# A change to a kernel

A Trainium2 kernel in raw Bass. Each change is traced through the code before it is run; then its result is given, and at the end why.

## The inputs

From the reference program:

~~~python
kernel_name = 'mk_macaron_d1_jaxref_r8_58b2b0'
~~~

The reference program's inputs, by name, type and shape:

~~~text
L0_attn_x: float32 [32, 256, 128]
L0_attn_Wq: float32 [128, 128]
L0_attn_bq: float32 [128]
L0_attn_Wk: float32 [128, 128]
L0_attn_bk: float32 [128]
L0_attn_Wv: float32 [128, 128]
L0_attn_bv: float32 [128]
L0_attn_gamma: float32 [128]
L0_attn_beta: float32 [128]
L0_ffn_k0: bool [256, 512]
L0_ffn_k1: bool [512, 512]
L0_ffn_k2: bool [512, 128]
L0_ffn_s0: float32 []
L0_ffn_s1: float32 []
L0_ffn_s2: float32 []
~~~

## The kernel

This version passes the check below. Parts that the changes do not touch are left out, as marked.

~~~python
import numpy as np
from contextlib import ExitStack
import concourse.bass as bass
from concourse import mybir
from concourse.alu_op_type import AluOpType as ALU
F32 = mybir.dt.float32
F16 = mybir.dt.float16
U8 = mybir.dt.uint8
ACT = mybir.ActivationFunctionType
AX = mybir.AxisListType
RMAX = bass.bass_isa.ReduceOp.max
P = 128
SEQ = 256
TILE = 512
TT = TILE // P
HEADS, HD = 16, 8
GROUPS, LANES = 4, 4
ROWS = 32
PARTS = 3
SLOTS = PARTS + 1
CTX_ROWS = ROWS // 2
V_COLS = ROWS + CTX_ROWS
UNITS = 32
PAIRS = UNITS // 2
HALF = 16
HB = 8
MAXES = HB // 2
HIDDEN = 512
KC = HIDDEN // P
EPS = 1e-5
XN_SCALE = 2.0 ** 8
W0_UNIT = 0.5
W1_UNIT = 2.0 ** -8
Q_MAX = 2.0 ** 13
M_UNIT = 2.0 ** -14
FFN_OUT = 0.5 * 2 * 2 / (XN_SCALE * W0_UNIT / 2 * W1_UNIT)
PIECES = 16
PACE_ZERO = {5 + piece: piece for piece in range(PIECES)}
PACE_ALONE = {8 + piece * 23 // 15: piece for piece in range(PIECES)}
PACE_LAST = {3 + piece: piece for piece in range(PIECES)}
MISC = [("CT0", 7), ("LNT", 9), ("Q", 12), ("K", 14), ("CT1", 23), ("V", 29)]
AT = dict(MISC)
AT_ZERO = {"LNT": 2, "Q": 4, "K": 6, "V": 8}
AT_OWN_LAST = {"CT0": 7, "CT1": 19}
AT_LAST = {"CT0": 3, "CT1": 9}
AT_CONTEXT = {0: (0, 1), 3: (2,), 4: (3,), 16: (4, 5), 19: (6,), 20: (7,)}
AT_CONTEXT_EARLY = {0: (0, 1), 3: (2,), 5: (3,), 7: (4,), 8: (5,), 13: (6,), 16: (7,)}
AT_CONTEXT_OWN = (21, 25, 29)
AT_CONTEXT_LAST = (0, 3, 5, 7, 8)
AT_MAX = (10, 19, 26, 3)
AT_MAX_EARLY = (10, 17, 25, 2)
PREP_USES = ("LNT", "Q", "K", "V")
Z_USES = 10
Q_SPREADS = PARTS + 1
SPREADS = Q_SPREADS + PARTS
SPREADS_FIRST = 4
PROBS = 6
WARM_UP = 16
AT_STATS_A, AT_STATS_B, AT_STATS_PREP = (3, 6), (23, 27), (19, 26)
AT_STATS_A_ALONE, AT_STATS_B_ZERO, AT_STATS_PREP_ZERO = (3, 4), (28, 29), (25, 31)
AT_STATS_NEXT_A, AT_STATS_NEXT_A_LAST = 27, 15
AT_STATS_TAIL, AT_STATS_TAIL_EARLY, AT_STATS_TAIL_LAST = (11, 28), (11, 22), (8, 11)
FFN_IN = {2: 0, 3: 1, 4: 2, 5: 3}
FFN_MID = tuple((6 + n, 2 * n, 2 * n + 2) for n in range(8))
FFN_MID_DONE = {7: 0, 9: 1, 11: 2, 13: 3}
FFN_OUT_AT = {14: (0, 1), 15: (2, 3)}
FFN_RESIDUAL = 15
class Iteration:
    def __init__(self, t, par, cur=True, prev=True, prep=True, ffn_a=None, ffn_b=None,
                 next_a=None, next_b=None, misc_base=None, pace=None, own_contexts=False):
        self.t, self.par, self.cur, self.prev, self.prep = t, par, cur, prev, prep
        self.ffn_a, self.ffn_b = ffn_a, ffn_b
        self.pace = pace
        self.next_a, self.next_b = next_a, next_b
        self.own_contexts = own_contexts
        self.stats_a = cur and ffn_a is not None
        names = [n for n, _ in MISC if
                 (n in PREP_USES and prep) or (n in ("CT0", "CT1") and prev)]
        self.misc = {n: misc_base + i for i, n in enumerate(names)}
def macaron_layer(nc, x, wq, bq, wk, bk, wv, bv, gamma, beta, k0, k1, k2, s0, s1, s2, out):
    tokens = x.shape[0] * x.shape[1]
    TILES = tokens // TILE
    x_flat = x.rearrange("n s d -> (n s d)")
    out_flat = out.rearrange("n s d -> (n s d)")
    with ExitStack() as ctx:
        def sb(name, shape, dt=F32):
            return ctx.enter_context(nc.sbuf_tensor(name, shape, dt))
        def bank(name):
            return ctx.enter_context(nc.psum_tensor(name, [P, TILE], F32))
        def sem(name):
            return ctx.enter_context(nc.semaphore(name))
        ident = sb("ident", [P, P])
        ident16 = sb("ident16", [P, P], F16)
        lane_order = sb("lane_order", [P, P])
        k0_raw = sb("k0_raw", [P, 2, HIDDEN], U8)
        k1_raw = sb("k1_raw", [P, KC, HIDDEN], U8)
        k2_raw = sb("k2_raw", [P, KC, P], U8)
        w0 = sb("w0", [P, HIDDEN], F16)
        w0_diff = sb("w0_diff", [P, HIDDEN], F16)
        w1 = sb("w1", [P, KC, HIDDEN], F16)
        w2 = sb("w2", [P, KC, P], F16)
        s_raw = sb("s_raw", [P, 3])
        s_sign = sb("s_sign", [P, 2])
        s_tmp = sb("s_tmp", [P, 4])
        w0_scale = sb("w0_scale", [P, 1])
        w1_scale = sb("w1_scale", [P, 2])
        ffn_scale = sb("ffn_scale", [P, 1])
        w_raw = sb("w_raw", [P, 3, P])
        w_sq = sb("w_sq", [P, 3, P])
        w_fit = sb("w_fit", [P, 3, P])
        b_raw = sb("b_raw", [P, 3])
        b_abs = sb("b_abs", [P, 3])
        b_fit = sb("b_fit", [P, 3])
        w_norm = sb("w_norm", [P, 3])
        w_bound = sb("w_bound", [P, 3])
        w_most = sb("w_most", [P, 3])
        w_inv = sb("w_inv", [P, 3])
        w_factor = sb("w_factor", [P, 3])
        score_tmp = sb("score_tmp", [P, 1])
        score_scale = sb("score_scale", [P, 1])
        v_unscale = sb("v_unscale", [P, 1])
        wt_hi = sb("wt_hi", [P, 3, P], F16)
        wt_lo = sb("wt_lo", [P, 3, P], F16)
        gamma_b = sb("gamma_b", [P, P])
        beta_b = sb("beta_b", [P, P])
        bv_b = sb("bv_b", [P, P])
        minus_half = sb("minus_half", [P, TT])
        plus_half = sb("plus_half", [P, 3])
        eps = sb("eps", [P, TT])
        x0 = sb("x0", [P, TT, P])
        x1 = [sb(f"x1_{i}", [P, TT, P]) for i in range(2)]
        x2 = [sb(f"x2_{i}", [P, TT, P]) for i in range(2)]
        x3 = sb("x3", [P, TT, P])
        ffn_bn = sb("ffn_bn", [P, TT, 6])
        ffn_mv = sb("ffn_mv", [P, TT, 2])
        ffn_xc = sb("ffn_xc", [P, TT, P])
        ffn_ve = sb("ffn_ve", [P, TT])
        ffn_rs = sb("ffn_rs", [P, TT])
        ffn_xn = sb("ffn_xn", [P, TT, P])
        ffn_hi = sb("ffn_hi", [P, 9, TILE], F16)
        ffn_lo = sb("ffn_lo", [P, 9, TILE], F16)
        att_bn = sb("att_bn", [P, TT, 6])
        att_mv = sb("att_mv", [P, TT, 2])
        att_xc = sb("att_xc", [P, TT, P])
        att_ve = sb("att_ve", [P, TT])
        att_rs = sb("att_rs", [P, TT])
        att_xn = [sb(f"att_xn{i}", [P, TT, P]) for i in range(2)]
        att_hi = sb("att_hi", [P, TILE], F16)
        att_lo = sb("att_lo", [P, TILE], F16)
        qk_hi = [sb(f"{n}_hi", [P, TILE], F16) for n in "qk"]
        qk_lo = [sb(f"{n}_lo", [P, TILE], F16) for n in "qk"]
        q_rows = [sb(f"q_rows{i}", [P, GROUPS, TILE], F16) for i in range(2)]
        k_rows = [sb(f"k_rows{i}", [P, GROUPS, TILE], F16) for i in range(2)]
        v_cols = [sb(f"v_cols{i}", [P, TT, HEADS, V_COLS]) for i in range(2)]
# ... lines 155 to 157 left out
        max_parts = sb("max_parts", [P, 2 * LANES, 2, 2], F16)
        max_rows = sb("max_rows", [4 * LANES, SEQ], F16)
        no_max = sb("no_max", [P, TILE], F16)
        probs = [sb(f"probs{i}", [P, LANES, TILE]) for i in range(PROBS)]
        ctx_t = sb("ctx_t", [P, GROUPS, SEQ])
        den = sb("den", [P, 2, HEADS])
        ctx_n = sb("ctx_n", [P, 2, P])
# ... lines 165 to 173 left out
        x1_beta = [sb(f"x1_beta{i}", [P, TT, P]) for i in range(2)]
        ps_z = [bank(f"ps_z{i}") for i in range(2)]
        ps_s = ctx.enter_context(nc.psum_tensor("ps_s", [P, 2, TILE], F32))
        ps_t = ctx.enter_context(nc.psum_tensor("ps_t", [P, 2, TILE], F32))
        ps_c = bank("ps_c")
        ps_m = bank("ps_m")
        s_ffn_in = sem("ffn_params_loaded")
# ... lines 181 to 193 left out
        f_bn, f_mv, f_rs, f_xn = sem("ffn_bn_done"), sem("ffn_mv_done"), sem("ffn_rstd_steps"), sem("ffn_xn_done")
        z_full, z_hi, z_free = sem("z_full"), sem("z_hi_made"), sem("z_free")
        a_bn, a_mv, a_rs, a_xn = sem("att_bn_done"), sem("att_mv_done"), sem("att_rstd_steps"), sem("att_xn_done")
        m_full, m_hi, m_free = sem("misc_full"), sem("misc_hi_made"), sem("misc_free")
        mt_full, mt_free = sem("max_transposed"), sem("max_copied")
        s_spread = sem("rows_spread")
        s_full, s_max = sem("scores_full"), sem("max_done")
        s_mscaled = sem("max_scaled")
        s_mparts = sem("max_parts_made")
        s_mrows = sem("max_rows_placed")
# ... lines 204 to 211 left out
        T = TILES
        def first_ffn(tile):
            return tile if tile <= 3 else 2 * tile - 4
        def second_ffn(tile):
            return 2 * tile + 5 if tile <= T - 5 else T + tile
        def full(t, r):
            return Iteration(t, r, ffn_a=second_ffn(t - 2), ffn_b=first_ffn(t + 2),
                             next_b=first_ffn(t + 3) if t + 3 < T else None, misc_base=6 * t + 2)
        head = [Iteration(0, 0, prev=False, ffn_b=2, next_b=3, misc_base=4, pace=PACE_ZERO),
                Iteration(1, 1, ffn_b=3, next_b=4, misc_base=8)]
        LOOP_FROM, LOOP_TO = 2, TILES - 2
        tail = [Iteration(T - 2, 0, ffn_a=second_ffn(T - 4), misc_base=6 * (T - 2) + 2, pace=PACE_ALONE),
                Iteration(T - 1, 1, prep=False, ffn_a=second_ffn(T - 3), next_a=second_ffn(T - 2),
                          misc_base=6 * (T - 1) + 2, pace=PACE_ALONE, own_contexts=True),
                Iteration(T, 0, cur=False, prep=False, ffn_a=second_ffn(T - 2),
                          next_a=second_ffn(T - 1), misc_base=6 * (T - 1) + 4, pace=PACE_LAST)]
        LAST_FFN = second_ffn(T - 1)
        assert LAST_FFN == 2 * T - 1
        assert (LOOP_TO - LOOP_FROM) % 2 == 0 and LOOP_FROM % 2 == 0
        def run(eng, steps):
            for it in head:
                steps(it)
            for t in range(LOOP_FROM, LOOP_TO):
                steps(full(t, t % 2))
            for it in tail:
                steps(it)
        CONST_IDENT, CONST_NORM = 4, 10
        SETD_W0, SETD_FFN, SETD_SQUARES, SETD_BOUND, SETD_FIT, SETD_ALL = 7, 11, 13, 15, 19, 24
        AT_WT, AT_WT_HI, AT_WT_LO = 11, 12, 13
        FIRST = {3: "LNT", 4: "Q", 5: "K", 6: "V"}
        def at(it, name):
            if not it.cur:
                return AT_LAST[name]
            if it.own_contexts:
                return AT_OWN_LAST[name]
            return (AT if it.prev else AT_ZERO)[name]
        def at_max(it):
            return AT_MAX_EARLY if it.own_contexts else AT_MAX
        def at_max_last(it):
            return at_max(it)[3] if it.cur else 1
        def at_tails(it):
            return (AT_STATS_TAIL_LAST if not it.cur else AT_STATS_TAIL_EARLY if it.own_contexts
                    else AT_STATS_TAIL)
        def at_stats_a(it):
            return AT_STATS_A_ALONE if it.pace else AT_STATS_A
        def at_stats_b(it):
            return AT_STATS_B if it.prev else AT_STATS_B_ZERO
        def at_stats_prep(it):
            return AT_STATS_PREP if it.prev else AT_STATS_PREP_ZERO
        def ffn_work(it, s):
            if it.pace:
                f = it.ffn_b if it.ffn_a is None else it.ffn_a
                return [(f, it.ffn_b is None, it.pace[s])] if s in it.pace else []
            if 0 <= s < HALF and it.ffn_b is not None:
                return [(it.ffn_b, False, s)]
            if s >= HALF and it.ffn_a is not None:
                return [(it.ffn_a, True, s - HALF)]
            return []
        def softmax_pairs(it, s):
            if not it.cur:
                return it.t - 1, 1 - it.par, (HALF // 2 + s,) if s < HALF // 2 else ()
            if s % 2:
                return it.t, it.par, ()
            if s < HALF:
                return it.t - 1, 1 - it.par, ((s + HALF) // 2,) if it.prev else ()
            return it.t, it.par, ((s - HALF) // 2,)
        def contexts(it, s):
            if not it.cur:
                return it.t - 1, 1 - it.par, (AT_CONTEXT_LAST.index(s) + 3,) if s in AT_CONTEXT_LAST else ()
            if it.own_contexts and s in AT_CONTEXT_OWN:
                return it.t, it.par, (AT_CONTEXT_OWN.index(s),)
            when = AT_CONTEXT_EARLY if it.own_contexts else AT_CONTEXT
            return it.t - 1, 1 - it.par, when.get(s, ()) if it.prev else ()
        def pair_of(p):
            return p // (PAIRS // 2), p // 2 % GROUPS, 2 * (p % 2)
        def softmax_lane(p):
            return 2 - 2 * (p % 2)
        def at_least(eng, s, n):
            if not isinstance(n, int) or n > 0:
                eng.wait_ge(s, n)
        block = ctx.enter_context(nc.Block())
        @block.sync
        def _(sp):
            def start_of(t):
                return t * (TILE * P) if isinstance(t, int) else sp.snap(t * (TILE * P))
            def tile_rows(flat, start):
                return flat[bass.ds(start, TILE * P)].rearrange("(b p a d) -> p b a d", b=2, p=P, a=2)
            def load_x(start):
                sp.dma_start(x0[:].rearrange("p (b a) d -> p b a d", b=2), tile_rows(x_flat, start)).then_inc(s_x0, 16)
            def store_x3(start):
                sp.dma_start(tile_rows(out_flat, start), x3[:].rearrange("p (b a) d -> p b a d", b=2)).then_inc(s_out, 16)
            def spread(par, lo, hi):
                for n in range(lo, hi):
                    if n < Q_SPREADS:
                        src = (qk_hi[0], qk_hi[0], qk_lo[0], no_max)[n]
                        sp.dma_start(q_rows[par][n::SLOTS, :, :], src[:]).then_inc(s_spread, 16)
                    else:
                        part = n - Q_SPREADS
                        sp.dma_start(k_rows[par][part::SLOTS, :, :],
                                     (qk_lo if part == 1 else qk_hi)[1][:]).then_inc(s_spread, 16)
            def place_max(t, par, hb):
                sp.wait_ge(mt_free, 4 * t + hb + 1)
                b, g0 = hb // 2, 2 * (hb % 2)
                sp.dma_start(q_rows[par][PARTS::ROWS // 2, g0:g0 + 2, b * SEQ:(b + 1) * SEQ],
                             max_rows[:]).then_inc(s_mrows, 16)
            load_x(start_of(0))
# ... lines 318 to 326 left out
            for dst, src in ((gamma_b, gamma), (beta_b, beta), (bv_b, bv)):
                sp.dma_start(dst[:], src.partition_broadcast(P)).then_inc(s_norm_in, 16)
            sp.wait_ge(z_free, Z_USES)
            load_x(start_of(2))
            sp.wait_ge(m_free, 2)
# ... lines 332 to 334 left out
            def steps(it):
                t, par = it.t, it.par
                if t - 1 >= 2:
                    start = start_of(t - 3)
                    sp.wait_ge(z_free, Z_USES * (second_ffn(t - 3) + 1))
                    store_x3(start)
                if it.prev:
                    place_max(t - 1, 1 - par, 3)
                if it.cur and it.prev:
                    place_max(t, par, 0)
                if not it.prev:
                    sp.wait_ge(m_free, it.misc["K"] + 1)
                    spread(1 - par, 0, SPREADS)
                    place_max(t, par, 0)
                if it.next_b is not None:
                    start = start_of(t + 3)
                    sp.wait_ge(z_free, Z_USES * (it.ffn_b + 1))
                    load_x(start)
                if it.prep and it.prev:
                    sp.wait_ge(m_free, it.misc["K"] + 1)
                    sp.wait_ge(t_full, PAIRS * t + 1)
                    spread(1 - par, 0, SPREADS_FIRST)
                if it.cur:
                    place_max(t, par, 1)
                if it.prep and it.prev:
                    spread(1 - par, SPREADS_FIRST, SPREADS)
                if it.cur:
                    place_max(t, par, 2)
                if not it.cur:
                    start = start_of(t - 2)
                    sp.wait_ge(z_free, Z_USES * (it.ffn_a + 1))
                    store_x3(start)
            run(sp, steps)
            sp.wait_ge(z_free, Z_USES * (LAST_FFN + 1))
            store_x3(start_of(TILES - 1))
            sp.wait_ge(s_out, 16 * TILES)
        @block.gpsimd
        def _(pool):
            g = nc.gpsimd
            g.memset(ident[:], 0.0).then_inc(s_const, 1)
            g.memset(ident16[:], 0.0).then_inc(s_const, 1)
            pool.wait_ge(s_const, 2)
            for m in (ident, ident16):
                g.affine_select(out=m[:], in_=m[:], compare_op=ALU.not_equal, fill=1.0, base=0,
                                pattern=[[-1, P]], channel_multiplier=1).then_inc(s_const, 1)
# ... lines 380 to 390 left out
            def normalize(dst, src, mv, xc, ve, rs, n, steps_done, k, done):
                shape = [P, n, P]
                g.tensor_tensor(ve[:], mv[:, :, 1], eps[:, 0:n], ALU.add).then_inc(steps_done, 1)
                g.tensor_tensor(xc[:], src, mv[:, :, 0:1].broadcast_to(shape), ALU.subtract)
                pool.wait_ge(steps_done, k + 1)
                g.tensor_tensor(rs[:], ve[:], minus_half[:, 0:n], ALU.pow).then_inc(steps_done, 1)
                pool.wait_ge(steps_done, k + 2)
                g.tensor_tensor(dst, xc[:], rs[:].unsqueeze(2).broadcast_to(shape), ALU.mult).then_inc(done, 1)
            def ffn_norm(f, src):
                at_least(pool, z_full, Z_USES * f - (Z_USES - 1))
                pool.wait_ge(f_mv, f + 1)
                normalize(ffn_xn[:], src[:], ffn_mv, ffn_xc, ffn_ve, ffn_rs, TT, f_rs, 2 * f, f_xn)
            def att_norm(t, par):
                pool.wait_ge(a_mv, t + 1)
                normalize(att_xn[par][:], x1[par][:], att_mv, att_xc, att_ve, att_rs, TT, a_rs, 2 * t, a_xn)
            def split_max(t, hb):
                n = 4 * t + hb
                pool.wait_ge(s_max, MAXES * (n + 1))
                at_least(pool, mt_full, n)
                g.tensor_tensor(max_scaled[:], row_max[hb % 2][:], max_unit[:], ALU.mult)
                g.tensor_tensor(max_parts[:, :, 0, :], row_max[hb % 2][:], max_unit[:], ALU.mult).then_inc(s_mscaled, 1)
                pool.wait_ge(s_mscaled, n + 1)
                g.tensor_tensor(max_parts[:, :, 1, :], max_scaled[:], max_parts[:, :, 0, :],
                                ALU.subtract).then_inc(s_mparts, 1)
            def tail_y(t, b, par, use):
                pool.wait_ge(s_base, t + 1)
                pool.wait_ge(m_free, use + 1)
                g.tensor_tensor(att_y[:], ctx_n[:], xn_bv[par][:, 2 * b:2 * b + 2, :], ALU.add).then_inc(s_y, 1)
            def tail_norm(t, b, par):
                n = 2 * t + b
                pool.wait_ge(t_mv, n + 1)
                normalize(tail_n[:], att_y[:], tail_mv, tail_xc, tail_ve, tail_rs, 2, t_rs, 2 * n, t_n)
                pool.wait_ge(t_n, 2 * n + 1)
                g.tensor_tensor(tail_g[:], tail_n[:], gamma_b[:].unsqueeze(1).broadcast_to([P, 2, P]),
                                ALU.mult).then_inc(t_n, 1)
                pool.wait_ge(t_n, 2 * n + 2)
                g.tensor_tensor(x2[par][:, 2 * b:2 * b + 2, :], tail_g[:], x1_beta[par][:, 2 * b:2 * b + 2, :],
                                ALU.add).then_inc(s_x2, 1)
            def tail_base(t, par):
                at_least(pool, s_x2, 2 * (t - 1))
                g.tensor_tensor(x1_beta[par][:], x1[par][:], beta_b[:].unsqueeze(1).broadcast_to([P, TT, P]), ALU.add)
                g.tensor_tensor(xn_bv[par][:], att_xn[par][:], bv_b[:].unsqueeze(1).broadcast_to([P, TT, P]),
                                ALU.add).then_inc(s_base, 1)
            pool.wait_ge(s_const, CONST_NORM)
# ... lines 435 to 446 left out
            def steps(it):
                t, par = it.t, it.par
                if it.prev:
                    split_max(t - 1, 3)
                alone = it.pace and it.stats_a
                if alone:
                    ffn_norm(it.ffn_a, x2[par])
                if it.prep:
                    att_norm(t + 1, 1 - par)
                if not it.prev:
                    ffn_norm(it.ffn_b, x0)
                if it.cur:
                    tail_base(t, par)
                if it.stats_a and not alone:
                    ffn_norm(it.ffn_a, x2[par])
                if it.cur:
                    split_max(t, 0)
                if it.prev:
                    tail_y(t - 1, 0, 1 - par, it.misc["CT0"])
                    tail_norm(t - 1, 0, 1 - par)
                if it.cur:
                    split_max(t, 1)
                    if not it.own_contexts:
                        split_max(t, 2)
                if it.prev:
                    tail_y(t - 1, 1, 1 - par, it.misc["CT1"])
                if it.next_b is not None:
                    ffn_norm(it.next_b, x0)
                if it.prev:
                    tail_norm(t - 1, 1, 1 - par)
                if it.own_contexts:
                    split_max(t, 2)
                if it.next_a is not None:
                    ffn_norm(it.next_a, x2[1 - par])
            run(pool, steps)
        @block.tensor
        def _(pe):
            def bank_of(use):
                return ps_z[use % 2]
            def ffn_transpose(f):
                at_least(pe, z_free, Z_USES * f - 1)
                pe.wait_ge(f_xn, f + 1)
                for i in range(TT):
                    last = pe.transpose(bank_of(0)[:, i * P:(i + 1) * P], ffn_xn[:, i, :], ident[:])
                last.then_inc(z_full, 1)
            def ffn_in(f, m):
                pe.wait_ge(z_free, Z_USES * f + 1 + max(0, m - 1))
                o = bank_of(1 + m)
                pe.matmul(o[:], w0[:, m * P:(m + 1) * P], ffn_hi[:, 0, :], start=True, stop=False)
                pe.matmul(o[:], w0[:, m * P:(m + 1) * P], ffn_lo[:, 0, :], start=False, stop=True).then_inc(z_full, 1)
            def ffn_mid(f, n):
                m, k = n // KC, n % KC
                o = bank_of(5 + m)
                pe.wait_ge(z_free, Z_USES * f + max(2 + k, 4 + m))
                w = w1[:, k, m * P:(m + 1) * P]
                pe.matmul(o[:], w, ffn_hi[:, 1 + k, :], start=(k == 0), stop=False)
                last = pe.matmul(o[:], w, ffn_lo[:, 1 + k, :], start=False, stop=(k == KC - 1))
                if k == KC - 1:
                    last.then_inc(z_full, 1)
            def ffn_out(f, i, k):
                o = bank_of(9)[:, i * P:(i + 1) * P]
                if i == 0:
                    pe.wait_ge(z_free, Z_USES * f + max(6 + k, 8))
                pe.matmul(o, ffn_hi[:, 5 + k, i * P:(i + 1) * P], w2[:, k, :], start=(i == 0 and k == 0),
                          stop=False)
                last = pe.matmul(o, ffn_lo[:, 5 + k, i * P:(i + 1) * P], w2[:, k, :], start=False,
                                 stop=(i == TT - 1 and k == KC - 1))
                if i == TT - 1 and k == KC - 1:
                    last.then_inc(z_full, 1)
            def ffn_piece(f, s):
                if s == 0:
                    ffn_transpose(f)
                elif s in FFN_IN:
                    ffn_in(f, FFN_IN[s])
                for at, lo, hi in FFN_MID:
                    if s == at:
                        for n in range(lo, hi):
                            ffn_mid(f, n)
                for k in FFN_OUT_AT.get(s, ()):
                    for i in range(TT):
                        ffn_out(f, i, k)
            pairs_done, uses_done, last_max = [0], [0], {"c": 0, "m": 0}
            def misc_wait(use):
                at_least(pe, m_free, use)
                at_least(pe, mt_free, last_max["m"])
                uses_done[0] = use + 1
            def att_transpose(t, par, use):
                misc_wait(use)
                pe.wait_ge(a_xn, t + 1)
                for i in range(TT):
                    last = pe.transpose(ps_m[:, i * P:(i + 1) * P], att_xn[par][:, i, :], ident[:])
                last.then_inc(m_full, 1)
            def project(w, use):
                misc_wait(use)
                n = 0
                for ww in (wt_hi, wt_lo):
                    for xx in (att_hi, att_lo):
                        last = pe.matmul(ps_m[:], ww[:, w, :], xx[:], start=(n == 0), stop=(n == 3))
                        n += 1
                last.then_inc(m_full, 1)
            def project_v(use):
                misc_wait(use)
                for i in range(TT):
                    n = 0
                    for xx in (att_hi, att_lo):
                        for ww in (wt_hi, wt_lo):
                            last = pe.matmul(ps_m[:, i * P:(i + 1) * P], xx[:, i * P:(i + 1) * P], ww[:, 2, :],
                                             start=(n == 0), stop=(n == 3))
                            n += 1
                last.then_inc(m_full, 1)
            def scores_wait(t, p):
                n = PAIRS * t + p
                if p == 0:
                    pe.wait_ge(s_spread, 16 * SPREADS * (t + 1))
                at_least(pe, s_max, n)
            def scores(par, p, i, a):
                b, g, j = pair_of(p)
                r = slice(ROWS * (j + i), ROWS * (j + i + 1))
                c = b * SEQ + a * P
                return pe.matmul(ps_s[:, i, a * SEQ:(a + 1) * SEQ], q_rows[par][r, g, c:c + P],
                                 k_rows[par][r, g, b * SEQ:(b + 1) * SEQ], start=True, stop=True)
            def shifted_wait(t, p):
                if p % (HB // 2) == 0:
                    pe.wait_ge(s_mrows, 16 * (4 * t + p // (HB // 2) + 1))
                at_least(pe, s_exp, PAIRS * t + p)
            def shifted(par, p, i, a):
                b, g, _ = pair_of(p)
                j = softmax_lane(p) + i
                r = slice(ROWS * j, ROWS * (j + 1))
                c = b * SEQ + a * P
                return pe.matmul(ps_t[:, i, a * SEQ:(a + 1) * SEQ], k_rows[par][r, g, c:c + P],
                                 q_rows[par][r, g, b * SEQ:(b + 1) * SEQ], start=True, stop=True)
            def lanes(it, s):
                tile, parity, pairs = softmax_pairs(it, s)
                first = it.cur and s % 2 == 0
                if first:
                    scores_wait(it.t, s // 2)
                for p in pairs:
                    shifted_wait(tile, p)
                for a in range(2):
                    for i in range(2):
                        if first:
                            last = scores(it.par, s // 2, i, a)
                            if (a, i) == (1, 1):
                                last.then_inc(s_full, 1)
                    for i in range(2):
                        for p in pairs:
                            last = shifted(parity, p, i, a)
                            if (a, i) == (1, 1):
                                last.then_inc(t_full, 1)
            def context(t, par, grp):
                b, g = grp // GROUPS, grp % GROUPS
                n = 2 * GROUPS * t + grp
                pe.wait_ge(s_exp, 2 * n + 2)
                if g % 2 == 0:
                    at_least(pe, c_free, pairs_done[0])
                    at_least(pe, mt_free, last_max["c"])
                for a in range(2):
                    v = v_cols[par][:, 2 * b + a].rearrange("p h c -> p (h c)")
                    for j in range(LANES):
                        col = V_COLS * (2 * LANES * (g // 2) + 2 * j + g % 2) - CTX_ROWS * (g % 2)
                        last = pe.matmul(ps_c[ROWS * j:ROWS * (j + 1), 0:SEQ], v[:, col:col + ROWS],
                                         probs[n % PROBS][:, j, a * SEQ:(a + 1) * SEQ],
                                         start=(a == 0 and g % 2 == 0), stop=(a == 1 and g % 2 == 1))
                last.then_inc(c_full, 1)
                pairs_done[0] = GROUPS * t + (grp + 1) // 2
            def context_transpose(t, b, use):
                misc_wait(use)
                pe.wait_ge(c_free, GROUPS * t + 2 * (b + 1))
                for a in range(2):
                    for pair in range(2):
                        c = (2 * a + pair) * P
                        last = pe.transpose(ps_m[:, c:c + P], ctx_t[:, 2 * b + pair, a * P:(a + 1) * P], ident[:])
                last.then_inc(m_full, 1)
            def max_transpose(t, hb):
                if hb % 2:
                    at_least(pe, m_free, uses_done[0])
                    o = ps_m
                else:
                    at_least(pe, c_free, pairs_done[0])
                    o = ps_c
                at_least(pe, mt_free, 4 * t + hb)
                pe.wait_ge(s_mparts, 4 * t + hb + 1)
                for a in range(2):
                    last = pe.transpose(o[:].bitcast(F16)[0:4 * LANES, 2 * SEQ + a * P:2 * SEQ + (a + 1) * P],
                                        max_parts[:, a * LANES:(a + 1) * LANES].rearrange("p j c g -> p (j c g)"),
                                        ident16[:])
                last.then_inc(mt_full, 1)
                last_max["m" if hb % 2 else "c"] = 4 * t + hb + 1
            def project_weights():
                pe.wait_ge(s_setd, SETD_FIT)
                for i, order in enumerate((lane_order, lane_order, ident)):
                    pe.matmul(ps_c[:, i * P:(i + 1) * P], w_fit[:, i, :], order[:], start=True, stop=True)
                for i in range(2):
                    last = pe.matmul(ps_c[:, 3 * P + i:3 * P + i + 1], lane_order[:], b_raw[:, i:i + 1],
                                     start=True, stop=True)
                last.then_inc(s_wt, 1)
            pe.wait_ge(s_const, CONST_NORM)
            for i in range(WARM_UP):
                pe.matmul(ps_s[:, 0, :], ident16[:], ident16[:].unsqueeze(1).broadcast_to([P, TT, P]), start=True, stop=True)
            for s in range(16):
                if s == 1:
                    pe.wait_ge(s_setd, SETD_FFN)
                elif s == FFN_MID[0][0]:
                    pe.wait_ge(s_w1, 1)
                ffn_piece(0, s)
                if s == AT_WT:
                    project_weights()
            pe.wait_ge(s_setd, SETD_ALL)
            for s in range(16):
                ffn_piece(1, s)
                what = FIRST.get(s)
                if what == "LNT":
                    att_transpose(0, 0, 0)
                elif what == "Q":
                    project(0, 1)
                elif what == "K":
                    project(1, 2)
                elif what == "V":
                    project_v(3)
            def steps(it):
                t, par = it.t, it.par
                for s in range(UNITS):
                    lanes(it, s)
                    pieces = [(f, piece) for f, _, piece in ffn_work(it, s)]
                    for f, piece in pieces:
                        if piece == 0:
                            ffn_piece(f, piece)
                    tile, parity, groups = contexts(it, s)
                    for g in groups:
                        context(tile, parity, g)
                    if it.prev and s == at_max_last(it):
                        max_transpose(t - 1, 3)
                    if it.cur and s in at_max(it)[:3]:
                        max_transpose(t, at_max(it).index(s))
                    for f, piece in pieces:
                        if piece:
                            ffn_piece(f, piece)
                    if it.prev:
                        for b in range(2):
                            if s == at(it, f"CT{b}"):
                                context_transpose(t - 1, b, it.misc[f"CT{b}"])
                    if it.prep:
                        if s == at(it, "LNT"):
                            att_transpose(t + 1, 1 - par, it.misc["LNT"])
                        if s == at(it, "Q"):
                            project(0, it.misc["Q"])
                        if s == at(it, "K"):
                            project(1, it.misc["K"])
                        if s == at(it, "V"):
                            project_v(it.misc["V"])
            run(pe, steps)
            for s in range(16):
                ffn_piece(LAST_FFN, s)
        @block.scalar
        def _(act):
            a_ = nc.scalar
            def z_split(f, use):
                act.wait_ge(z_full, Z_USES * f + use + 1)
                a_.activation(ffn_hi[:, use, :], ps_z[use % 2][:], ACT.Relu if use else ACT.Copy,
                              scale=1.0 if use else XN_SCALE).then_inc(z_hi, 1)
            def ffn_piece(f, s):
                if s == 0:
                    z_split(f, 0)
                elif s in FFN_IN:
                    z_split(f, 1 + FFN_IN[s])
                elif s in FFN_MID_DONE:
                    z_split(f, 5 + FFN_MID_DONE[s])
            def att_split(use):
                act.wait_ge(m_full, use + 1)
                a_.activation(att_hi[:], ps_m[:], ACT.Copy, scale=XN_SCALE).then_inc(m_hi, 1)
            def qk_split(w, use):
                act.wait_ge(m_full, use + 1)
                a_.activation(qk_hi[w][:], ps_m[:], ACT.Identity, bias=b_fit[:, w:w + 1]).then_inc(m_hi, 1)
            def v_copy(t, par, use):
                act.wait_ge(m_full, use + 1)
                at_least(act, c_full, 2 * GROUPS * (t - 1))
                a_.activation(v_cols[par][:].rearrange("p t h c -> p (t h) c")[:, :, 0:HD],
                              ps_m[:].rearrange("p (n i) -> p n i", i=HD), ACT.Copy,
                              scale=v_unscale[:, 0:1]).then_inc(m_free, 1)
            def exps(t, p):
                grp = p // 2
                act.wait_ge(t_full, PAIRS * t + p + 1)
                n = 2 * GROUPS * t + grp
                if p % 2 == 0:
                    at_least(act, c_full, n - PROBS + 1)
                j = softmax_lane(p)
                a_.activation(probs[n % PROBS][:, j:j + 2, :], ps_t[:], ACT.Exp,
                              scale=score_scale[:, 0:1]).then_inc(s_exp, 1)
            def copy_max(t, hb):
                act.wait_ge(mt_full, 4 * t + hb + 1)
                at_least(act, s_mrows, 16 * (4 * t + hb))
                o = ps_m if hb % 2 else ps_c
                a_.activation(max_rows[:], o[:].bitcast(F16)[0:4 * LANES, 2 * SEQ:3 * SEQ], ACT.Copy).then_inc(mt_free, 1)
            def context_copy(t, grp):
                if grp % 2:
                    act.wait_ge(c_full, 2 * GROUPS * t + grp + 1)
                    a_.activation(ctx_t[:, grp // 2, :], ps_c[:, 0:SEQ], ACT.Copy).then_inc(c_free, 1)
            ffn_piece(0, 0)
            act.wait_ge(s_setd, SETD_W0)
            a_.activation(w1[:], k1_raw[:], ACT.Identity, bias=w1_scale[:, 1:2], scale=w1_scale[:, 0:1]).then_inc(s_w1, 1)
            for s in range(1, 16):
                ffn_piece(0, s)
                if s == AT_WT_HI:
                    act.wait_ge(s_wt, 1)
                    a_.activation(wt_hi[:].rearrange("p i n -> p (i n)"), ps_c[:, 0:3 * P], ACT.Copy).then_inc(s_wthi, 1)
            act.wait_ge(s_setd, SETD_ALL)
            for s in range(16):
                ffn_piece(1, s)
                what = FIRST.get(s)
                if what == "LNT":
                    att_split(0)
                elif what == "Q":
                    qk_split(0, 1)
                elif what == "K":
                    qk_split(1, 2)
                elif what == "V":
                    act.wait_ge(s_vfill[0], 2)
                    v_copy(0, 0, 3)
                elif s == 7:
                    act.wait_ge(m_free, 3)
                    act.wait_ge(s_kfill[0], 1)
                    for part in range(PARTS):
                        a_.dma_start(k_rows[0][part::SLOTS, :, :],
                                     (qk_lo if part == 1 else qk_hi)[1][:]).then_inc(s_spread, 16)
            act.wait_ge(s_vfill[1], 2)
            def steps(it):
                t, par = it.t, it.par
                for s in range(UNITS):
                    if it.prev and s - 1 == at_max_last(it):
                        copy_max(t - 1, 3)
                    if it.cur and s - 1 in at_max(it)[:3]:
                        copy_max(t, at_max(it).index(s - 1))
                    tile, _, pairs = softmax_pairs(it, s)
                    for p in pairs:
                        exps(tile, p)
                    pieces = [(f, piece) for f, _, piece in ffn_work(it, s)]
                    for f, piece in pieces:
                        if piece == 0:
                            ffn_piece(f, piece)
                    tile, _, groups = contexts(it, s)
                    for g in groups:
                        context_copy(tile, g)
                    for f, piece in pieces:
                        if piece:
                            ffn_piece(f, piece)
                    if it.prep:
                        if s == at(it, "LNT"):
                            att_split(it.misc["LNT"])
                        if s == at(it, "Q"):
                            qk_split(0, it.misc["Q"])
                        if s == at(it, "K"):
                            qk_split(1, it.misc["K"])
                        if s == at(it, "V"):
                            v_copy(t + 1, 1 - par, it.misc["V"])
# ... lines 802 to 805 left out
        def _(dve):
            v = nc.vector
            done = [0]
            def step(ins):
                done[0] += 1
                ins.then_inc(s_setd, 1)
            def so_far():
                dve.wait_ge(s_setd, done[0])
# ... lines 814 to 832 left out
            def setup_squares():
                dve.wait_ge(s_proj_in, 16 * 6)
                step(v.tensor_tensor(w_sq[:], w_raw[:], w_raw[:], ALU.mult))
                so_far()
                step(v.tensor_reduce(w_bound[:], w_sq[:], AX.X, ALU.add))
                assert done[0] == SETD_SQUARES
            def setup_bound():
                step(v.scalar_tensor_tensor(out=b_abs[:], in0=b_raw[:], scalar=-1.0, in1=b_raw[:], op0=ALU.mult, op1=ALU.max))
                so_far()
                dve.wait_ge(s_setp, 1)
                step(v.scalar_tensor_tensor(out=w_inv[:], in0=w_norm[:], scalar=float(P) ** 0.5, in1=b_abs[:],
                                            op0=ALU.mult, op1=ALU.add))
                assert done[0] == SETD_BOUND
# ... lines 846 to 858 left out
            def setup_projections():
                step(v.tensor_scalar(score_tmp[:], w_norm[:, 0:1], w_norm[:, 1:2], Q_MAX ** -2, ALU.mult, ALU.mult))
                so_far()
                step(v.tensor_scalar(score_scale[:], score_tmp[:], float(1.0 / np.sqrt(HD)), None, ALU.mult))
                step(v.tensor_scalar(v_unscale[:], w_norm[:, 2:3], 1.0 / Q_MAX, None, ALU.mult))
                dve.wait_ge(s_wthi, 1)
                step(v.tensor_tensor(b_fit[:, 0:2], ps_c[:, 3 * P:3 * P + 2], w_factor[:, 0:2], ALU.mult))
                step(v.tensor_tensor(wt_lo[:].rearrange("p i n -> p (i n)"), ps_c[:, 0:3 * P],
                                     wt_hi[:].rearrange("p i n -> p (i n)"), ALU.subtract))
                assert done[0] == SETD_ALL
                so_far()
            def stats(src, bn, n, bn_done):
                for i in range(n):
                    last = v.bn_stats(bn[:, i, :], src[:, i, :])
                last.then_inc(bn_done, 1)
            def mean_var(bn, mv, n, mv_done):
                for i in range(n):
                    last = v.bn_aggr(mv[:, i, :], bn[:, i, :])
                last.then_inc(mv_done, 1)
            def ffn_stats(src):
                stats(src, ffn_bn, TT, f_bn)
            def ffn_mean_var(f):
                mean_var(ffn_bn, ffn_mv, TT, f_mv)
            def ffn_mean_var_wait(f):
                at_least(dve, f_xn, f)
                dve.wait_ge(f_bn, f + 1)
            def z_rest(f, use):
                dve.wait_ge(z_hi, 9 * f + use + 1)
                if use:
                    v.scalar_tensor_tensor(out=ffn_lo[:, use, :], in0=ps_z[use % 2][:], scalar=0.0,
                                           in1=ffn_hi[:, use, :], op0=ALU.max, op1=ALU.subtract).then_inc(z_free, 1)
                else:
                    v.scalar_tensor_tensor(out=ffn_lo[:, 0, :], in0=ps_z[0][:], scalar=XN_SCALE,
                                           in1=ffn_hi[:, 0, :], op0=ALU.mult, op1=ALU.subtract).then_inc(z_free, 1)
            def ffn_residual(f, src, dst, stored=None, based=None):
                dve.wait_ge(z_full, Z_USES * f + Z_USES)
                if based is not None:
                    dve.wait_ge(s_base, based)
                if stored is not None:
                    at_least(dve, s_out, 16 * stored)
                v.scalar_tensor_tensor(out=dst[:].rearrange("p t d -> p (t d)"), in0=ps_z[1][:],
                                       scalar=ffn_scale[:, 0:1], in1=src[:].rearrange("p t d -> p (t d)"),
                                       op0=ALU.mult, op1=ALU.add).then_inc(z_free, 1)
            def ffn_piece(f, s, src, dst, stored=None, based=None):
                if s == 0:
                    z_rest(f, 0)
                elif s in FFN_IN:
                    z_rest(f, 1 + FFN_IN[s])
                elif s in FFN_MID_DONE:
                    z_rest(f, 5 + FFN_MID_DONE[s])
                elif s == FFN_RESIDUAL:
                    ffn_residual(f, src, dst, stored, based)
            def att_stats(par, f):
                dve.wait_ge(z_free, Z_USES * (f + 1))
                stats(x1[par], att_bn, TT, a_bn)
            def att_mean_var_wait(t):
                at_least(dve, a_xn, t)
                dve.wait_ge(a_bn, t + 1)
            def att_rest(t):
                dve.wait_ge(m_hi, 3 * t + 1)
                v.scalar_tensor_tensor(out=att_lo[:], in0=ps_m[:], scalar=XN_SCALE, in1=att_hi[:],
                                       op0=ALU.mult, op1=ALU.subtract).then_inc(m_free, 1)
            def qk_rest(t, w):
                dve.wait_ge(m_hi, 3 * t + 2 + w)
                v.scalar_tensor_tensor(out=qk_lo[w][:], in0=ps_m[:], scalar=b_fit[:, w:w + 1], in1=qk_hi[w][:],
                                       op0=ALU.add, op1=ALU.subtract).then_inc(m_free, 1)
            def row_maxima(t, p):
                b, g, j = pair_of(p)
                hb = p // (HB // 2)
                dve.wait_ge(s_full, PAIRS * t + p + 1)
                if p % (HB // 2) == 0:
                    at_least(dve, s_mparts, 4 * t + hb - 1)
                v.tensor_reduce(row_max[hb % 2][:].rearrange("p (a l) e -> p l a e", a=2)[:, j:j + 2, :, g % 2],
                                ps_s[:].rearrange("p l (a k) -> p l a k", a=2), AX.X, ALU.max).then_inc(s_max, 1)
            def contexts_by_head():
                return ps_m[:].rearrange("p (a h r) -> p a h r", a=2, r=CTX_ROWS)
            def context_den(t, b, use):
                dve.wait_ge(m_full, use + 1)
                v.reciprocal(den[:], contexts_by_head()[:, :, :, HD]).then_inc(s_den, 1)
            def context_norm(t, b):
                dve.wait_ge(s_den, 2 * t + b + 1)
                at_least(dve, s_y, 2 * t + b)
                v.tensor_tensor(ctx_n[:].rearrange("p a (h i) -> p a h i", i=HD), contexts_by_head()[:, :, :, 0:HD],
                                den[:].unsqueeze(3).broadcast_to([P, 2, HEADS, HD]), ALU.mult).then_inc(m_free, 1)
            def tail_stats(t, b):
                dve.wait_ge(s_y, 2 * t + b + 1)
                stats(att_y, tail_bn, 2, t_bn)
# ... lines 946 to 988 left out
            def steps(it):
                t, par = it.t, it.par
                for s in range(UNITS):
                    next_prep = it.ffn_b is not None
                    at_next_a = AT_STATS_NEXT_A if it.cur else AT_STATS_NEXT_A_LAST
                    tails = at_tails(it)
                    stats_a, stats_b, stats_prep = at_stats_a(it), at_stats_b(it), at_stats_prep(it)
                    norm_prep = next_prep and s == stats_prep[1]
                    norm_b = it.next_b is not None and s == stats_b[1]
                    norm_a = it.stats_a and s == stats_a[1]
                    norm_next_a = it.next_a is not None and s == at_next_a + 1
                    norm_tail = it.prev and s - 1 in tails
                    if norm_prep:
                        att_mean_var_wait(t + 2)
# ... lines 1003 to 1016 left out
                    for f, second, piece in pieces:
                        if second:
                            ffn_piece(f, piece, x2[par], x3, stored=t - 2)
                        else:
                            ffn_piece(f, piece, x0, x1[par], based=t + 1)
                    if not maxima_first and it.cur and s % 2 == 0:
                        row_maxima(t, s // 2)
                    if norm_prep:
# ... lines 1025 to 1033 left out
                    for b in range(2):
                        if it.prev and s - 1 == at(it, f"CT{b}"):
                            context_den(t - 1, b, it.misc[f"CT{b}"])
                    if it.prev:
                        for b in range(2):
                            if s - 1 == at(it, f"CT{b}"):
                                context_norm(t - 1, b)
                        if s in tails:
                            tail_stats(t - 1, tails.index(s))
                    if it.prep:
                        if s - 1 == at(it, "LNT"):
                            att_rest(t + 1)
# ... lines 1046 to 1049 left out
                    if next_prep and s == stats_prep[0]:
                        att_stats(par, it.ffn_b)
                    if it.next_b is not None and s == stats_b[0]:
                        dve.wait_ge(s_x0, 16 * (t + 3))
                        ffn_stats(x0)
                    if it.stats_a and s == stats_a[0]:
                        dve.wait_ge(s_x2, 2 * (t - 1))
                        ffn_stats(x2[par])
                    if it.next_a is not None and s == at_next_a:
                        dve.wait_ge(s_x2, 2 * t)
                        ffn_stats(x2[1 - par])
            run(dve, steps)
            for s in range(16):
                ffn_piece(LAST_FFN, s, x2[(TILES - 1) % 2], x3, stored=TILES - 1)
NAMES = ["L0_attn_x", "L0_attn_Wq", "L0_attn_bq", "L0_attn_Wk", "L0_attn_bk", "L0_attn_Wv", "L0_attn_bv",
         "L0_attn_gamma", "L0_attn_beta", "L0_ffn_k0", "L0_ffn_k1", "L0_ffn_k2", "L0_ffn_s0", "L0_ffn_s1", "L0_ffn_s2"]
def kernel(**inputs):
# ... lines 1067 to 1070 left out
    for name in NAMES:
# ... lines 1072 to 1075 left out
        args.append(nc.dram_tensor(name, a.shape, mybir.dt.from_np(a.dtype), kind="ExternalInput").ap())
    shape = inputs["L0_attn_x"].shape
    args.append(nc.dram_tensor("y", shape, F32, kind="ExternalOutput").ap())
# ... lines 1079 to 1082 left out
~~~

## The check

Each version is built for the chip and then run in the instruction-level simulator with its race detector on. The run must end, and the outputs must be finite and agree with the reference within bounds. A version can fail by a data race, a semaphore race, a deadlock, NaN or inf, wrong values, a read of memory that it has not written, or a refusal by the build. The simulator fills memory that was never written with NaN and refuses most reads of bytes that still belong to an earlier tile. The race detector takes semaphore waits and drains, with what follows from them, as order. Queue order serves between TensorE's matmuls and transposes, except in the row-tile case below; on another engine it does not order a compute instruction's write after an earlier compute instruction's read, whatever the distance. It also counts as data races, when nothing orders them, two engines on one PSUM bank and 32-partition quadrant, reads included; two matmuls from different row tiles of one tiling mode into one bank and quadrant; and two Pool instructions in which different Q7 cores both read or both write the same 16 partitions, the cores being counted from each operand's start partition. A wait on an engine's compute instruction covers its earlier compute instructions. Most reads of SBUF or PSUM bytes last written under another tensor's name are refused, padding included.

## Change 1, to the kernel above

~~~diff
--- before.py
+++ after.py
@@ -56,6 +56,8 @@
 SPREADS_FIRST = 4
 PROBS = 6
 WARM_UP = 16
+WARM_BETWEEN, WARM_ROWS, WARM_NORM, WARM_ALONE = 5, 20, 12, 8
+WARM_LAST = {0: 10, 2: 8, 4: 5, 6: 5, 14: 8}
 AT_STATS_A, AT_STATS_B, AT_STATS_PREP = (3, 6), (23, 27), (19, 26)
 AT_STATS_A_ALONE, AT_STATS_B_ZERO, AT_STATS_PREP_ZERO = (3, 4), (28, 29), (25, 31)
 AT_STATS_NEXT_A, AT_STATS_NEXT_A_LAST = 27, 15
@@ -641,9 +643,11 @@
                     last = pe.matmul(ps_c[:, 3 * P + i:3 * P + i + 1], lane_order[:], b_raw[:, i:i + 1],
                                      start=True, stop=True)
                 last.then_inc(s_wt, 1)
+            def warm(o, n, cols):
+                for i in range(n):
+                    pe.matmul(o, ident16[:], ident16[:].unsqueeze(1).broadcast_to([P, cols, P]), start=True, stop=True)
             pe.wait_ge(s_const, CONST_NORM)
-            for i in range(WARM_UP):
-                pe.matmul(ps_s[:, 0, :], ident16[:], ident16[:].unsqueeze(1).broadcast_to([P, TT, P]), start=True, stop=True)
+            warm(ps_s[:, 0, :], WARM_UP, TT)
             for s in range(16):
                 if s == 1:
                     pe.wait_ge(s_setd, SETD_FFN)
@@ -666,12 +670,25 @@
                     project_v(3)
             def steps(it):
                 t, par = it.t, it.par
+                alone = it.pace and it.stats_a
                 for s in range(UNITS):
+                    if not it.prev and s == UNITS - 10:
+                        pe.wait_ge(z_free, Z_USES * (it.ffn_b + 1))
+                        warm(ps_z[1][:, 0:SEQ], WARM_ROWS, 2)
                     lanes(it, s)
+                    if not it.prev and s > UNITS - 10 and s % 2:
+                        warm(ps_z[1][:, 0:SEQ], WARM_BETWEEN, 2)
                     pieces = [(f, piece) for f, _, piece in ffn_work(it, s)]
                     for f, piece in pieces:
                         if piece == 0:
+                            if t == 1:
+                                warm(ps_z[1][:, 0:SEQ], WARM_NORM, 2)
+                            if alone:
+                                pe.wait_ge(z_free, Z_USES * f)
+                                warm(ps_z[1][:], WARM_ALONE, TT)
                             ffn_piece(f, piece)
+                            if alone and it.prep:
+                                warm(ps_z[1][:], WARM_ALONE, TT)
                     tile, parity, groups = contexts(it, s)
                     for g in groups:
                         context(tile, parity, g)
@@ -696,7 +713,10 @@
                         if s == at(it, "V"):
                             project_v(it.misc["V"])
             run(pe, steps)
+            pe.wait_ge(s_max, PAIRS * TILES)
             for s in range(16):
+                if s in WARM_LAST:
+                    warm(ps_s[:, 0, :], WARM_LAST[s], TT)
                 ffn_piece(LAST_FFN, s)
         @block.scalar
         def _(act):
~~~

### Trace

1. The diff, hunk by hunk.
- Hunk 1: new integer constants `WARM_BETWEEN, WARM_ROWS, WARM_NORM, WARM_ALONE` and the dict `WARM_LAST`.
- Hunk 2: the warm-up loop becomes `warm(o, n, cols)`, TensorE matmuls of `ident16` with `start=True, stop=True` and no increment; first call into `ps_s[:, 0, :]`.
- Hunk 3: TensorE `steps` gains warm writes into `ps_z[1]` at five places and two waits on `z_free`.
- Hunk 4: after `run`, a wait `s_max >= PAIRS * TILES`, then warm writes into `ps_s[:, 0, :]` between pieces of `LAST_FFN`.

2. Operands. With `cols=2` the moving operand is [128, 2, 128] fp16 in SBUF, 256 columns, and the output `ps_z[1][:, 0:SEQ]` is [128, 256] fp32. With `cols=TT` it is 512 columns into [128, 512], one bank, the limit the Trainium skill, "PSUM — Partial Sum Buffer", gives for one matmul. `ident16` is finished by Pool at `s_const` 4, and `pe.wait_ge(s_const, CONST_NORM)` stands before every call. All warm matmuls use the full 128 rows, so no row-tile pair of one tiling mode arises. No memory is added. The first call expands to the 16 removed matmuls.

3. Who uses `ps_z[1]`. `bank_of(use)` is `ps_z[use % 2]`, so the odd uses 1, 3, 5, 7, 9 of each FFN f. ScalarE reads it in `z_split`, VectorE in `z_rest` after `z_hi`, each raising `z_free`. The last reader is `ffn_residual` (`in0=ps_z[1][:]`), the tenth increment, so `z_free = 10*(f+1)` means the bank is free of f. The next write is `ffn_in(f+1, 0)` with `start=True` over all 512 columns, so warm data is overwritten. Each warm write therefore needs TensorE to have seen `z_free >= 10*f`, where f is the FFN not yet at piece 2.

4. Iteration 0, `s == UNITS - 10` = 22. Here `ffn_b=2` and `PACE_ZERO` maps s = 5..20 to pieces 0..15, so all TensorE pieces of FFN 2 are issued by s = 20. The new wait is `z_free >= 30`, the residual of FFN 2. Can it be met? VectorE issues the residual at s = 21, waiting for `z_full >= 30` (TensorE s = 20), `s_base >= 1` (`tail_base(0)`, after `att_norm(1)` and `ffn_norm(2)`, both needed before s = 5) and earlier `row_maxima` up to s = 20. None needs TensorE work at s = 22 or later. The writes at s = 22, 23, 25, 27, 29, 31 follow the wait, and no FFN piece runs in s = 21..31. Closed by `pe.wait_ge(z_free, Z_USES * (it.ffn_b + 1))`.

5. Iteration `t == 1`: `ffn_b=3`, `ffn_a=None`, no pace. `ffn_work` yields piece 0 only at s = 0, f = 3; for s >= 16 it yields nothing. The warm write has no wait of its own; the needed value is `z_free >= 30`, which TensorE waited for at step 4. FFN 3 first touches `ps_z[1]` at s = 2. The earlier wait on the same engine orders it.

6. Which iterations are `alone`. It needs `it.pace` and `stats_a = cur and ffn_a is not None`. Iteration 0 has no `ffn_a`; iteration T has `cur=False`. That leaves T-2 (f = `second_ffn(T-4)` = 2T-4, `prep` true) and T-1 (f = 2T-3, `prep=False`). `PACE_ALONE` gives s = 8 + piece*23//15: piece 0 at 8, piece 1 at 9, piece 2 at 11, piece 14 at 29, piece 15 at 31. The previous FFN of T-2 is `second_ffn(T-5)` = 2T-5, the `ffn_a` of iteration T-3; so the numbering is consecutive.

7. The wait `z_free >= 10*f` at s = 8. It asks for the residual of FFN f-1, issued by VectorE at s = 0 of this iteration, ahead of everything else VectorE does in it. Its waits are `z_full` (TensorE, previous iteration) and `s_out >= 16*stored`. For T-2, `stored` = T-5 needs stores of tiles 0..T-6; tile T-6 is stored at the head of sync iteration T-3, after its own `z_free` count. No cycle runs through TensorE at s = 8. The warm write into all of `ps_z[1]` follows the wait.

8. The second warm at T-2, after `ffn_piece(f, 0)`. `ffn_transpose` writes `bank_of(0)`, which ScalarE and VectorE then read; that is `ps_z[0]`, another bank. `ps_z[1]` has no reader until `z_full >= 10*f + 2`, raised by the last matmul of `ffn_in(f, 0)` at s = 11. The Trainium skill, "PSUM — Partial Sum Buffer", states that matmuls start and complete in program order, so that increment covers the warm writes too. No accumulation group is open in `ps_z[1]` between pieces 0 and 2, so `start=True` clears no live bits.

9. Hunk 4, the count. `row_maxima` raises `s_max` once per even s when `it.cur`: 16 per tile. `split_max` waits `MAXES * (n + 1)` with n = 4t + hb, reaching 4*4T = 16T, which agrees with `PAIRS * TILES`. Iterations 0..T-1 have `cur`, so the last `tensor_reduce` on `ps_s` gives exactly 16T, in iteration T-1. One call site, the `maxima_first` branch of VectorE `steps`, is left out. TensorE has by then waited on `s_mrows` for `4*(T-1)+3+1`, which descends from `split_max(T-1, 3)` and its wait on 16T, so the value is reachable.

10. Hunk 4, the writes. `ps_s` has one printed reader, `row_maxima`, and the wait is on its final increment. The warm writes at s = 0, 2, 4, 6, 14 go to bank 0 of `ps_s`, while the open groups of `LAST_FFN` lie in `ps_z`; `first_mm` clears only the bank it writes. The earlier `scores` writes came from 32-row tiles, the warm ones from the full array, and those scores were consumed before `s_max` reached 16T. Nothing reads `ps_s` afterwards.

11. Semaphores. The change adds no increment. The new waits name values of single-producer counts in the printed lines: `z_free` rises only on VectorE, and the sync queue waits on the same multiples of `Z_USES`; `s_max` rises only in `row_maxima`. Each value belongs to one increment.

12. Weighing. Each warm write lands in a bank whose last reader has been waited for, and before a `start=True` overwrite or after the last use. The riskiest new access is `warm(ps_z[1][:, 0:SEQ], WARM_NORM, 2)` at `t == 1`, which carries no wait itself and is closed by `pe.wait_ge(z_free, Z_USES * (it.ffn_b + 1))` at s = 22 of iteration 0. Some VectorE waits are left out and remain the residual doubt for a hang. The version is expected to pass.

Verdict before the run: it passes the check (chance of passing: 90 in 100).

### Result

The version passed the check. It also gave the right result on a Trainium2 chip.

## Why change 1 passed

A near version failed with a data race:

~~~text
PsumBankConflict: PSUM bank conflict (core 0): Activation READ(ps_c) and the earlier PE WRITE(ps_c) both use PSUM bank 6, partitions 0-31, and nothing orders them: the earlier instruction is PE instruction #426 and engine Activation is only synchronized with PE instructions through #421.
Prior Instruction I-2220 :  PE Matmult out=[dt.float32@ps_c_set:[[512, 128], [1, 256]]] in=[dt.float16@ident16_set:[[128, 128], [0, 2], [1, 128]], dt.float16@ident16_set:[[128, 128], [1, 128]]] start_tensor_calc=True stop_tensor_calc=True tile_size=(128, 128) tile_position=(0, 0) 
[cut]
~~~

From that version to this one:

~~~diff
--- before.py
+++ after.py
@@ -674,13 +674,14 @@
                 for s in range(UNITS):
                     if not it.prev and s == UNITS - 10:
-                        warm(ps_c[:, 0:SEQ], WARM_ROWS, 2)
+                        pe.wait_ge(z_free, Z_USES * (it.ffn_b + 1))
+                        warm(ps_z[1][:, 0:SEQ], WARM_ROWS, 2)
                     lanes(it, s)
                     if not it.prev and s > UNITS - 10 and s % 2:
-                        warm(ps_c[:, 0:SEQ], WARM_BETWEEN, 2)
+                        warm(ps_z[1][:, 0:SEQ], WARM_BETWEEN, 2)
                     pieces = [(f, piece) for f, _, piece in ffn_work(it, s)]
                     for f, piece in pieces:
                         if piece == 0:
                             if t == 1:
-                                warm(ps_c[:, 0:SEQ], WARM_NORM, 2)
+                                warm(ps_z[1][:, 0:SEQ], WARM_NORM, 2)
                             if alone:
                                 pe.wait_ge(z_free, Z_USES * f)
~~~

The risk lay in which PSUM bank takes the new warm matmuls, since they carry no increment and no reader waits for them. The rule is the check's: two engines on one bank and quadrant need a semaphore between them. The Trainium skill, "PSUM — Partial Sum Buffer", states the same and reports a collision even on disjoint columns.

The near version ran `warm(ps_c[:, 0:SEQ], ...)`. Its message names a 256-column `ident16` matmul into `ps_c`, PE instruction #426, against a ScalarE read ordered only through #421. The reader is cut from the message; likely it is `copy_max(0, 2)`. `max_transpose(0, 2)` writes `ps_c` at s = 26 and raises `mt_full`, ScalarE waits on TensorE only for that (its other wait, `s_mrows` 32, is for an earlier placement), and the `WARM_BETWEEN` = 5 matmuls at s = 27 follow it with no wait on `mt_free`; 426 − 421 = 5 fits. `context` writes the same columns safely through `at_least(pe, mt_free, last_max["c"])`.

The passing version moves these writes to `ps_z[1]`. Under `PACE_ZERO` FFN 2 ends at s = 20, and `pe.wait_ge(z_free, Z_USES * (it.ffn_b + 1))`, value 30, covers its last reader, `ffn_residual`. The next reader, `z_split(3, 1)`, waits for `z_full` 32, raised by `ffn_in(3, 0)` after the warm writes in TensorE order. `ps_z[1]` without that wait: not run.

The trace in hindsight. Steps 3 to 5 decided it: `ps_z[1]` is idle from `z_free` 30 until `ffn_in(3, 0)`. Step 7 recounts correctly: its `stored` = T-5 and its store of tile T-6 belong to the residual of FFN 2T-5. Step 3 is false in "each raising `z_free`" as far as it names ScalarE: `z_split` raises `z_hi`, and only VectorE raises `z_free`, as step 11 says. Step 9 drops a factor in "waited on `s_mrows` for `4*(T-1)+3+1`": `shifted_wait` asks for 16 times that. Neither slip changes the verdict. Steps 4, 7 and 9 rested partly on left-out VectorE lines, among them the `maxima_first` call of `row_maxima`; the finished run settles that hang doubt and the count of 16 per tile. The trace never examined why `ps_c` would have failed.

To carry over. When filler matmuls are added to keep TensorE warm, list every ScalarE and VectorE read and write of the target PSUM bank, whatever its columns. Find a wait on the last such access before the filler, and a later TensorE increment that the next such access waits for.
